# Filler matmuls on the tensor engine in the start-up steps of the first attention phase

A Trainium2 kernel in raw Bass, reviewed for correctness before it was run.

## The reference

~~~python
import numpy as np
import jax
import jax.numpy as jnp
def _softmax(x, axis=-1):
    return jax.nn.softmax(x, axis=axis)
def _gelu(x):
    return jax.nn.gelu(x, approximate=True)
def _silu(x):
    return jax.nn.silu(x)
def _sigmoid(x):
    return jax.nn.sigmoid(x)
def _layernorm(x, axis=-1, eps=1e-05):
    m = jnp.mean(x, axis=axis, keepdims=True)
    v = jnp.var(x, axis=axis, keepdims=True)
    return (x - m) / jnp.sqrt(v + eps)
def _scatter_add(tgt, idx, src, axis=0):
    return tgt.at[idx].add(src)
def _segment_sum(src, seg, n):
    return jax.ops.segment_sum(src, seg, n)
kernel_name = 'mk_xattn_ffn_d2_seqx_r4_0da4d4'
def setup_inputs(seed: int=0):
    np.random.seed(seed)
    _w = jnp.asarray
    def _rec_inputs():
        import jax
        import jax.numpy as jnp
        _rk = jax.random.key(seed)
        x = -0.0002928 + 1 * jax.random.normal(jax.random.fold_in(_rk, 1), (16, 112, 256), jnp.float32)
        _lenS = 112 - jax.random.randint(jax.random.fold_in(_rk, 7), (16,), 0, max(1, 112 // 4) + 1, jnp.int32)
        _lenS2 = 375 - jax.random.randint(jax.random.fold_in(_rk, 8), (16,), 0, max(1, 375 // 4) + 1, jnp.int32)
        _ctx_1024P = jax.random.normal(jax.random.fold_in(_rk, 11), (16, 16, 256), jnp.float32)
        _ctx_1024c = jax.random.dirichlet(jax.random.fold_in(_rk, 511), 0.3 * jnp.ones((16,), jnp.float32), (16, 375))
        _ctx_1024t = jnp.einsum('bsk,bkd->bsd', _ctx_1024c, _ctx_1024P)
        _ctx_1024t = _ctx_1024t * jax.lax.rsqrt(jnp.mean(jnp.square(_ctx_1024t)) + 1e-12) * 0.953939
        ctx_1024 = 1.43633e-05 + 1.0001 * (_ctx_1024t + 0.3 * jax.random.normal(jax.random.fold_in(_rk, 611), (16, 375, 256), jnp.float32))
        return (x, ctx_1024)
    x, ctx_1024 = _rec_inputs()
    def _L0_xattn_setup():
        import jax, jax.numpy as jnp
        import numpy as np
        D, H = (256, 16)
        DH = D // H
        def _split_heads(z):
            b, t, _ = z.shape
            return z.reshape(b, t, H, DH).transpose(0, 2, 1, 3)
        key = jax.random.key(seed)
        ks = jax.random.split(key, 11)
        b, t, ta = (2, 512, 375)
        s = 1.0 / np.sqrt(D)
        return {'x': jax.random.normal(ks[0], (b, t, D), dtype=jnp.float32), 'xa': jax.random.normal(ks[1], (b, ta, D), dtype=jnp.float32), 'Wqkv': jax.random.normal(ks[2], (D, 3 * D), dtype=jnp.float32) * s, 'bqkv': jax.random.normal(ks[3], (3 * D,), dtype=jnp.float32) * 0.01, 'Wqkv_aux': jax.random.normal(ks[4], (D, 3 * D), dtype=jnp.float32) * s, 'bqkv_aux': jax.random.normal(ks[5], (3 * D,), dtype=jnp.float32) * 0.01, 'Wo': jax.random.normal(ks[6], (D, D), dtype=jnp.float32) * s, 'bo': jax.random.normal(ks[7], (D,), dtype=jnp.float32) * 0.01, 'g': jnp.zeros((H,), dtype=jnp.float32)}
    _L0_xattn_all = _L0_xattn_setup()
    _L0_xattn_in = {k: v for k, v in _L0_xattn_all.items() if k in ('Wqkv', 'bqkv', 'Wqkv_aux', 'bqkv_aux', 'Wo', 'bo', 'g')}
    del _L0_xattn_all
    def _L0_ffn_setup():
        import jax, jax.numpy as jnp
        import numpy as np
        B, S, D, F, E = (2, 256, 256, 512, 8)
        key = jax.random.key(seed)
        ks = jax.random.split(key, 6)
        scale = 0.02
        return {'x': jax.random.normal(ks[0], (B, S, D), dtype=jnp.float32), 'W1': jax.random.normal(ks[1], (E, D, F), dtype=jnp.float32) * scale, 'b1': jnp.zeros((E, F), dtype=jnp.float32), 'W2': jax.random.normal(ks[2], (E, F, D), dtype=jnp.float32) * scale, 'b2': jnp.zeros((E, D), dtype=jnp.float32), 'Wr': jax.random.normal(ks[3], (D, E), dtype=jnp.float32) * scale, 'br': jnp.zeros((E,), dtype=jnp.float32)}
    _L0_ffn_all = _L0_ffn_setup()
    _L0_ffn_in = {k: v for k, v in _L0_ffn_all.items() if k in ('W1', 'b1', 'W2', 'b2', 'Wr', 'br')}
    del _L0_ffn_all
    def _L1_xattn_setup():
        import jax, jax.numpy as jnp
        import numpy as np
        D_MODEL = 256
        B, S = (4, 512)
        key = jax.random.key(seed)
        ks = jax.random.split(key, 10)
        s = 1.0 / np.sqrt(D_MODEL)
        return {'k': jax.random.normal(ks[0], (B, S, D_MODEL), jnp.float32), 'v': jax.random.normal(ks[1], (B, S, D_MODEL), jnp.float32), 'q': jax.random.normal(ks[2], (B, S, D_MODEL), jnp.float32), 'Wk': jax.random.normal(ks[3], (D_MODEL, D_MODEL), jnp.float32) * s, 'Wv': jax.random.normal(ks[4], (D_MODEL, D_MODEL), jnp.float32) * s, 'bv': jnp.zeros((D_MODEL,), jnp.float32), 'Wq': jax.random.normal(ks[5], (D_MODEL, D_MODEL), jnp.float32) * s, 'bq': jnp.zeros((D_MODEL,), jnp.float32), 'Wo': jax.random.normal(ks[6], (D_MODEL, D_MODEL), jnp.float32) * s, 'bo': jnp.zeros((D_MODEL,), jnp.float32)}
    _L1_xattn_all = _L1_xattn_setup()
    _L1_xattn_in = {k: v for k, v in _L1_xattn_all.items() if k in ('Wk', 'Wv', 'bv', 'Wq', 'bq', 'Wo', 'bo')}
    del _L1_xattn_all
    def _L1_ffn_setup():
        import jax, jax.numpy as jnp
        import numpy as np
        key = jax.random.key(seed)
        k1, k2, k3, k4 = jax.random.split(key, 4)
        B, T, M = (4, 512, 256)
        E, F = (16, 1024)
        x = jax.random.normal(k1, (B, T, M), dtype=jnp.float32) * 0.02
        Wg = jax.random.normal(k2, (M, E), dtype=jnp.float32) * 0.02
        w1 = jax.random.normal(k3, (E, M, F), dtype=jnp.float32) * 0.02
        w2 = jax.random.normal(k4, (E, F, M), dtype=jnp.float32) * 0.02
        return {'x': x, 'Wg': Wg, 'w1': w1, 'w2': w2}
    _L1_ffn_all = _L1_ffn_setup()
    _L1_ffn_in = {k: v for k, v in _L1_ffn_all.items() if k in ('Wg', 'w1', 'w2')}
    del _L1_ffn_all
    return {'x': x, 'ctx_1024': ctx_1024, 'L0_xattn_Wqkv': _L0_xattn_in['Wqkv'], 'L0_xattn_bqkv': _L0_xattn_in['bqkv'], 'L0_xattn_Wqkv_aux': _L0_xattn_in['Wqkv_aux'], 'L0_xattn_bqkv_aux': _L0_xattn_in['bqkv_aux'], 'L0_xattn_Wo': _L0_xattn_in['Wo'], 'L0_xattn_bo': _L0_xattn_in['bo'], 'L0_xattn_g': _L0_xattn_in['g'], 'L0_ffn_W1': _L0_ffn_in['W1'], 'L0_ffn_b1': _L0_ffn_in['b1'], 'L0_ffn_W2': _L0_ffn_in['W2'], 'L0_ffn_b2': _L0_ffn_in['b2'], 'L0_ffn_Wr': _L0_ffn_in['Wr'], 'L0_ffn_br': _L0_ffn_in['br'], 'L1_xattn_Wk': _L1_xattn_in['Wk'], 'L1_xattn_Wv': _L1_xattn_in['Wv'], 'L1_xattn_bv': _L1_xattn_in['bv'], 'L1_xattn_Wq': _L1_xattn_in['Wq'], 'L1_xattn_bq': _L1_xattn_in['bq'], 'L1_xattn_Wo': _L1_xattn_in['Wo'], 'L1_xattn_bo': _L1_xattn_in['bo'], 'L1_ffn_Wg': _L1_ffn_in['Wg'], 'L1_ffn_w1': _L1_ffn_in['w1'], 'L1_ffn_w2': _L1_ffn_in['w2']}
def reference(x, ctx_1024, L0_xattn_Wqkv, L0_xattn_bqkv, L0_xattn_Wqkv_aux, L0_xattn_bqkv_aux, L0_xattn_Wo, L0_xattn_bo, L0_xattn_g, L0_ffn_W1, L0_ffn_b1, L0_ffn_W2, L0_ffn_b2, L0_ffn_Wr, L0_ffn_br, L1_xattn_Wk, L1_xattn_Wv, L1_xattn_bv, L1_xattn_Wq, L1_xattn_bq, L1_xattn_Wo, L1_xattn_bo, L1_ffn_Wg, L1_ffn_w1, L1_ffn_w2):
    import jax
    import jax.numpy as jnp
    def _L0_xattn_ref(x, xa, Wqkv, bqkv, Wqkv_aux, bqkv_aux, Wo, bo, g):
        import jax, jax.numpy as jnp
        import numpy as np
        D, H = (256, 16)
        DH = D // H
        def _split_heads(z):
            b, t, _ = z.shape
            return z.reshape(b, t, H, DH).transpose(0, 2, 1, 3)
        qkv = x @ Wqkv + bqkv
        qkv_a = xa @ Wqkv_aux + bqkv_aux
        q, k, v = (_split_heads(c) for c in jnp.split(qkv, 3, axis=-1))
        qa, ka, va = (_split_heads(c) for c in jnp.split(qkv_a, 3, axis=-1))
        scale = 1.0 / jnp.sqrt(jnp.float32(DH))
        dots = jnp.einsum('bhqd,bhkd->bhqk', q, k) * scale
        dots_aux = jnp.einsum('bhqd,bhkd->bhqk', q, ka) * scale
        p = jax.nn.softmax(dots, axis=-1)
        pa = jax.nn.softmax(dots_aux, axis=-1)
        h_main = jnp.einsum('bhqk,bhkd->bhqd', p, v)
        h_aux = jnp.einsum('bhqk,bhkd->bhqd', pa, va)
        gate = jax.nn.sigmoid(g).reshape(1, H, 1, 1)
        out = h_main * (1.0 - gate) + h_aux * gate
        b, _, t, _ = out.shape
        out = out.transpose(0, 2, 1, 3).reshape(b, t, H * DH)
        return out @ Wo + bo
    def _L0_ffn_ref(x, W1, b1, W2, b2, Wr, br):
        import jax, jax.numpy as jnp
        import numpy as np
        B, S, D, F, E = (2, 256, 256, 512, 8)
        router_logits = jnp.einsum('bsd,de->bse', x, Wr) + br
        expert_idx = jnp.argmax(router_logits, axis=-1)
        h = jax.nn.relu(jnp.einsum('bsd,edf->ebsf', x, W1) + b1[:, None, None, :])
        y = jnp.einsum('ebsf,efd->ebsd', h, W2) + b2[:, None, None, :]
        onehot = jax.nn.one_hot(expert_idx, E, dtype=x.dtype)
        out = jnp.einsum('ebsd,bse->bsd', y, onehot)
        return out
    def _L1_xattn_ref(k, v, q, Wk, Wv, bv, Wq, bq, Wo, bo):
        import jax, jax.numpy as jnp
        import numpy as np
        D_MODEL = 256
        B, S = (4, 512)
        kp = jnp.einsum('bsd,ed->bse', k, Wk)
        vp = jnp.einsum('bsd,ed->bse', v, Wv) + bv
        qp = jnp.einsum('bsd,ed->bse', q, Wq) + bq
        scale = 1.0 / jnp.sqrt(jnp.float32(kp.shape[-1]))
        scores = jnp.einsum('bqd,bkd->bqk', qp, kp) * scale
        probs = jax.nn.softmax(scores, axis=-1)
        ctx = jnp.einsum('bqk,bkd->bqd', probs, vp)
        return jnp.einsum('bqd,ed->bqe', ctx, Wo) + bo
    def _L1_ffn_ref(x, Wg, w1, w2):
        import jax, jax.numpy as jnp
        import numpy as np
        d = x.shape[-1]
        xr = x.reshape(-1, d)
        S = xr.shape[0]
        E = Wg.shape[1]
        C = (S + E - 1) // E
        gate = jax.nn.softmax(xr @ Wg, axis=-1)
        idx = jnp.argmax(gate, axis=1)
        gates_s = jnp.take_along_axis(gate, idx[:, None], axis=1)[:, 0]
        onehot = jax.nn.one_hot(idx, E, dtype=jnp.int32)
        loc = jnp.sum((jnp.cumsum(onehot, axis=0) - 1) * onehot, axis=1)
        valid = loc < C
        loc_pad = jnp.minimum(loc, C)
        dispatched = jnp.zeros((E, C + 1, d), dtype=x.dtype).at[idx, loc_pad].set(xr)
        dispatched = dispatched[:, :C]
        h = jax.nn.relu(jnp.einsum('ecm,emf->ecf', dispatched, w1))
        expert_out = jnp.einsum('ecf,efm->ecm', h, w2)
        gathered = expert_out[idx, jnp.minimum(loc, C - 1)]
        combined = gathered * (gates_s * valid.astype(x.dtype))[:, None]
        return combined.reshape(x.shape)
    x = x + _L0_xattn_ref(_layernorm(x, axis=-1), ctx_1024, L0_xattn_Wqkv, L0_xattn_bqkv, L0_xattn_Wqkv_aux, L0_xattn_bqkv_aux, L0_xattn_Wo, L0_xattn_bo, L0_xattn_g)
    x = x + _L0_ffn_ref(_layernorm(x, axis=-1), L0_ffn_W1, L0_ffn_b1, L0_ffn_W2, L0_ffn_b2, L0_ffn_Wr, L0_ffn_br)
    x = x + _L1_xattn_ref(ctx_1024, ctx_1024, _layernorm(x, axis=-1), L1_xattn_Wk, L1_xattn_Wv, L1_xattn_bv, L1_xattn_Wq, L1_xattn_bq, L1_xattn_Wo, L1_xattn_bo)
    x = x + _L1_ffn_ref(_layernorm(x, axis=-1), L1_ffn_Wg, L1_ffn_w1, L1_ffn_w2)
    return x
_drawn_inputs = setup_inputs
def setup_inputs(seed=0):
    import zlib
    import numpy as np
    out = dict(_drawn_inputs(seed))
    spreads = {'L0_xattn_g': (0.0, 0.355),
     'L0_ffn_b1': (0.0, 0.298),
     'L0_ffn_b2': (0.0, 0.1),
     'L0_ffn_br': (0.0, 0.1),
     'L1_xattn_bv': (0.0, 0.1),
     'L1_xattn_bq': (0.0, 0.441),
     'L1_xattn_bo': (0.0, 0.1)}
    factors = {'L0_xattn_bqkv': 7.708,
     'L0_xattn_bqkv_aux': 6.291,
     'L0_xattn_bo': 3.888,
     'L1_ffn_Wg': 4.809,
     'L1_ffn_w1': 5.647,
     'L1_ffn_w2': 4.684}
    for name, (base, spread) in spreads.items():
        noise = np.random.default_rng([zlib.crc32(name.encode()), seed]).standard_normal(out[name].shape)
        drawn = base * np.exp(spread * noise) if base else spread * noise
        out[name] = jnp.asarray(drawn.astype(out[name].dtype))
    for name, factor in factors.items():
        out[name] = (out[name] * factor).astype(out[name].dtype)
    return out
~~~

## The kernel before

This version passed the check below.

Parts that the change does not touch are left out, as marked.

~~~python
import math
from contextlib import ExitStack
import concourse.bass as bass
from concourse import mybir
F32 = mybir.dt.float32
BF16 = mybir.dt.bfloat16
I32 = mybir.dt.int32
ALU = mybir.AluOpType
ACT = mybir.ActivationFunctionType
AX = mybir.AxisListType.X
B, T, D = 16, 112, 256
S = 375
H, DH = 16, 16
KC, NC = 125, 3
CHUNKS = ((0, 128), (128, 128), (256, S - 256))
KV = S + T
EPS = 1e-5
TERMS_Q = (0, 0, 1, 0, 2, 1)
TERMS_K = (0, 1, 0, 2, 0, 1)
NT = len(TERMS_Q)
QK = NT * DH
ROWS = QK + 6
HG = 4
P = 128
E0, F0 = 8, 512
ROW_TILES = B * T // P
TILES = ROW_TILES + E0 - 1
E1, F1 = 16, 1024
C1 = (B * T) // E1
N = B * T
REGION = N + P
ROW0 = D + 1
ROW1 = 2 * D + 2
K_WORDS = H * KV // 2
STACK = K_WORDS + H * T // 2
FIRST = 6
FEW = 5
RING = 2 * F1
assert RING == F1 // P * D
CLEAR_FROM = 4
LATE = B - 3
PROBS = 8
# ... lines 43 to 88 left out
def program(nc, a, out):
    with ExitStack() as ctx:
        g = Shared()
        g.nc = nc
        def sb(name, shape, dt=F32, where=ctx):
            return where.enter_context(nc.sbuf_tensor(name, shape, dt))
        def sem(name):
            handle = nc.alloc_semaphore(name=name)
# ... lines 97 to 100 left out
        def dram(name, shape, dt=F32):
            return nc.dram_tensor(name, shape, dt, kind="Internal").ap()
        def keep_busy(to, times):
            for _ in range(times):
                nc.tensor.matmul(to[:, 0:P], g.ident[:, :], g.ident[:, :], start=True, stop=True)
        g.sb, g.sem, g.dram, g.keep_busy = sb, sem, dram, keep_busy
        g.psum = ctx.enter_context(nc.psum_tensor("psum", [P, 8, 512], F32))
        g.bank = [g.psum[:, k, :] for k in range(8)]
# ... lines 109 to 169 left out
def attention0(nc, a, g_):
    sem, dram, psum, bank, xs, ident, ident16 = g_.sem, g_.dram, g_.psum, g_.bank, g_.xs, g_.ident, g_.ident16
    neg_half, eps = g_.neg_half, g_.eps
    with ExitStack() as phase:
# ... lines 174 to 237 left out
        PAD = P + 2 * T
# ... lines 239 to 656 left out
                            constant()
                        dve.wait_ge(s["scored"], n.count(8, k + 1))
                        if k == 0 and (n - 1).real():
                            dve.wait_ge(s["msplit"], n.count(4))
                        pair, h = side(n) + 2 - 2 * (k % 2), 2 * k
                        nc.vector.tensor_reduce(neg_max[:, 0, h:h + 2], psum[0:T, pair:pair + 2, 0:S], AX, ALU.max, negate=True)
                        nc.vector.tensor_reduce(neg_max[:, 1, h:h + 2], psum[0:T, pair:pair + 2, S:KV], AX, ALU.max, negate=True).then_inc(s["max_done"], 1)
                    if (b - 4).real() and not (b - 2).real():
                        if k == 1 and b.c != B + 3:
                            r.stats(dve, b - 4, xs, s["x1_ready"])
                        if k == 5:
                            r.norm(dve, b - 4, xs)
                if (b - 2).real():
                    n = b - 2
                    dve.wait_ge(s["max_done"], n.count(8, 8))
                    if (n - 1).real():
                        dve.wait_ge(s["mt_mm"], n.count())
                    nc.vector.tensor_copy(max_parts[:, :, 0, :], neg_max[:, :, :]).then_inc(s["msplit"], 1)
                    dve.wait_ge(s["msplit"], n.count(4, 1))
                    nc.vector.tensor_tensor(max_rest[:, :, :], neg_max[:, :, :], max_parts[:, :, 0, :], ALU.subtract).then_inc(s["msplit"], 1)
                    dve.wait_ge(s["msplit"], n.count(4, 2))
                    nc.vector.tensor_copy(max_parts[:, :, 1, :], max_rest[:, :, :]).then_inc(s["msplit"], 1)
                    dve.wait_ge(s["msplit"], n.count(4, 3))
                    nc.vector.tensor_tensor(max_parts[:, :, 2, :], max_rest[:, :, :], max_parts[:, :, 1, :], ALU.subtract).then_inc(s["msplit"], 1)
                if (b - 4).real() and (b - 2).real():
                    r.stats(dve, b - 4, xs, s["x1_ready"])
                if (b - 3).real():
                    normalise(b - 3, 0)
                    if b.c == B + 1:
                        r.norm(dve, b - 4, xs)
                    normalise(b - 3, 1)
                if (b - 4).real() and (b - 2).real() and b.c != B + 1:
                    r.norm(dve, b - 4, xs)
                if (b + 1).real() and b.c != 2:
                    ln(b + 1)
                if b.c == 1:
                    gates()
                if (b - 4).real():
                    r.choose(dve, b - 4, r.bias[:, :])
                if b.real():
                    if (b - 1).real():
                        dve.wait_ge(s["low_done"], b.count(2))
                    dve.wait_ge(s["high_done"], b.count(6, 1))
                    rest_k(b, 1)
                if (b - 4).real() and b.c != B + 2:
                    r.place_rows(dve, b - 4)
                    r.place_done(b - 4)
                if b.real():
                    dve.wait_ge(s["high_done"], b.count(6, 5))
                    rest_qk(b)
                    dve.wait_ge(s["high_done"], b.count(6, 6))
                    rest_k(b, 0)
                if b.c == 2:
                    ln(b + 1)
                if b.c == 0:
                    dve.wait_ge(s["rest_done"], 6)
                    dve.wait_ge(s["mid_done"], 1)
                    nc.vector.tensor_copy(k_parts[0][:, 1, :, :], k_rest[:, :, :]).then_inc(s["mid_done"], 1)
                    dve.wait_ge(s["mid_done"], 2)
                    dve.wait_ge(s["low_done"], 1)
                    nc.vector.tensor_tensor(k_parts[0][:, 2, :, :], k_rest[:, :, :], k_parts[0][:, 1, :, :], ALU.subtract).then_inc(s["low_done"], 1)
                    limit()
                if (b - 3).real():
                    n = b - 3
                    dve.wait_ge(s["wo_mm"], n.count(1, 1))
                    dve.wait_ge(s["xc_ready"], n.count(1, 1))
                    row = xs[:, n.at(), :].rearrange("t o d -> t (o d)")
                    nc.vector.tensor_tensor(row, bank[1][0:T, 0:D], row, ALU.add).then_inc(s["x1_ready"], 1)
                if b.c == B + 2:
                    r.stats(dve, b - 3, xs, s["x1_ready"])
                    r.place_rows(dve, b - 4)
                    r.place_done(b - 4)
                    dve.wait_ge(s["b1_mm"], 1)
                    nc.vector.tensor_copy(g_.b1[:, :, :], bank[0][:, 0:E0 * (F0 // P)].rearrange("p (e f) -> p e f", e=E0)).then_inc(s["b1_made"], 1)
                if b.c == B + 1:
                    dve.wait_ge(s["table_made"], 4)
                    dve.wait_ge(s["totals"], 1)
                    nc.vector.tensor_tensor(nexts_i[:, :], bank[2][0:1, 0:E0], table["regions"], ALU.add).then_inc(s["nexts_ready"], 1)
                if b.c == B + 3:
                    lay_out()
            unrolled_steps(dve, step)
        @block.tensor
        def _(pe):
            pe.wait_ge(s["consts"], 6)
            g_.keep_busy(bank[6], 12)
            def turn_bias():
                pe.wait_ge(s["bias_made"], 1)
                for h in range(2):
                    last = nc.tensor.transpose(bank[7][:, 3 * h:3 * h + 3], bias_turned[:, h, :], ident[0:3, 0:3])
                last.then_inc(s["bias_mm"], 1)
            def turn_constants():
                pe.wait_ge(s["bv_mix"], 1)
                for h in range(2):
                    last = nc.tensor.transpose(bank[3][:, h * T:(h + 1) * T], bv_mix[:, h * P:(h + 1) * P], ident[0:T, 0:T])
                last.then_inc(s["bv_mm"], 1)
            def constant_row():
                pe.wait_ge(s["bv_t"], 1)
                pe.wait_ge(s["o_loaded"], 32)
                for h in range(2):
                    last = nc.tensor.matmul(bank[3][0:T, 0:D], bv_t[:, h, :], wo[:, h, :], start=(h == 0), stop=(h == 1))
                last.then_inc(s["c_mm"], 1)
            def turn(n, u):
                pe.wait_ge(s["pv_out"], n.count(2, u + 1))
                for g in range(2):
                    for o in range(2):
                        k = 2 * g + o
                        last = nc.tensor.transpose(bank[6 + u][0:T, k * P:(k + 1) * P], pv[u][:, g, o, :], ident[:, :])
                last.then_inc(s["turned_mm"], 1)
            def turn_back(n, u):
                pe.wait_ge(s["mixed_made"], n.count(2, u + 1))
                nc.tensor.transpose(bank[6 + u][:, 0:T], mixed_rows[:, u, :], ident[0:T, 0:T]).then_inc(s["mixed_mm"], 1)
            def max_scores(n, k):
                if k == 0:
                    pe.wait_ge(s_stack[n.third], n.turn(192, 192, 3))
                    if (n + 1).real():
                        pe.wait_ge(s["rest_done"], n.count(6, 11))
                if k == 1:
                    if (n + 1).real():
                        pe.wait_ge(s["rest_done"], n.count(6, 12))
                    pe.wait_ge(s["v_ready"], n.count(3, 3))
                    if (n - 2).real():
                        pe.wait_ge(s["x1_ready"], (n - 2).count(1, 1))
                if k >= 2:
                    pe.wait_ge(s["max_done"], n.count(8, k - 1))
                for j in range(2):
                    h = 2 * k + j
                    rows = min(P, (H - h) * T)
                    last = nc.tensor.matmul(bank[side(n) + 2 - 2 * (k % 2) + j][0:rows, 0:KV], q_flat[n.third][0:QK, h * T:h * T + rows],
                                            k_stack[n.third][0:QK, h, :], start=True, stop=True)
                last.then_inc(s["scored"], 1)
            def logits(n, k):
                g, c = k // 4, k % 4
                if k < 2 and (n - 2).real():
                    if k == 0:
                        pe.wait_ge(*r.logits_read(n - 2))
                    elif (n - 2).c < LATE:
                        pe.wait_ge(*r.counts_read(n - 2))
                deep = 3 if n.c == B - 1 else 2
                if k >= deep:
                    pe.wait_ge(s["exp_done"], n.count(16, k - deep + 1))
                lo, keys = (S, T) if c == 0 else CHUNKS[c - 1]
                for j in range(4):
                    h = 4 * g + j
                    first = h * KV + lo
                    wide = min(P, H * KV - first)
                    last = nc.tensor.matmul(key_bank(n, k)[0:wide, j * T:(j + 1) * T], k_flat[n.third][:, first:first + wide],
                                            q_stack[n.third][:, h, :], start=True, stop=True)
                last.then_inc(s["logits_mm"], 1)
            def values(n, k):
                g, c = k // 4, k % 4
                pe.wait_ge(s["exp_done"], n.count(16, k + 1))
                if k in (0, 8) and (n - 1).real():
                    pe.wait_ge(s["mixed_ready"], (n - 1).count(2, k // 8 + 1))
                keys, chunk, o = (T, 3, 0) if c == 0 else (CHUNKS[c - 1][1], c - 1, 1)
                for j in range(4):
                    h = 4 * g + j
                    col = (2 * (g % 2) + o) * T
                    last = nc.tensor.matmul(bank[6 + g // 2][32 * j:32 * j + 32, col:col + T], v[n.parity][0:keys, chunk, h, :],
                                            probs[k % PROBS][0:keys, j, :], start=(c <= 1), stop=(c == 0 or c == 3))
                last.then_inc(s["pv_done"], 1)
            def total(n):
                pe.wait_ge(r.s["placing"], n.count(3, 1))
                to = bank[7 if n.c == B - 1 else 2]
                nc.tensor.matmul(to[0:1, 0:E0], r.ones[:, 0:1], g_.acc[1 - n.parity][:, :], start=True, stop=True).then_inc(s["totals"], 1)
            def turn_context(b, h):
                for c, (lo, keys) in enumerate(CHUNKS):
                    last = nc.tensor.transpose(bank[home(b) + 1 + h][:, lo:lo + keys], ctx_in[b.parity][0:keys, c, h * P:(h + 1) * P],
                                               ident[0:keys, 0:keys])
                return last
            def keys_of(b, h):
                for a_ in range(2):
                    last = nc.tensor.matmul(bank[home(b) + (0, 3)[h]][:, 0:S], w_p[:, a_, 2, h, :], ct[b.parity][:, a_, :],
                                            start=(a_ == 0), stop=(a_ == 1))
                last.then_inc(s[f"ka{h}_mm"], 1)
            def first_logits(n):
                if n.c == 0:
                    pe.wait_ge(s["sides_ready"], 16)
                if n.c == 1:
                    pe.wait_ge(s["others_ready"], 32)
                pe.wait_ge(s_mr[n.parity], n.turn(16, 16))
                logits(n, 0)
                logits(n, 1)
            def slots(b):
                n, ahead = b - 3, b - 2
                def keys(first, end):
                    if n.real():
                        for k in range(first, end):
                            logits(n, k)
                def maxima(first, end):
                    if ahead.real():
                        for k in range(first, end):
                            max_scores(ahead, k)
                def sums(first, end):
                    if n.real():
                        for k in range(first, end):
                            values(n, k)
                if n.c == B - 2:
                    first_logits(n)
                if n.c == 0:
                    maxima(0, 2)
                    pe.wait_ge(s["inv_gate_ready"], 9)
                    first_logits(n)
                if n.c == B - 1:
                    keys(2, 4)
                    total(b - 5)
                    for k in range(0, 12, 2):
                        sums(k, k + 2)
                        keys(k + 4, k + 6)
                    sums(12, 16)
                    return
                for half in range(2):
                    l, m, v_ = 2 + 7 * half, 4 * half, 7 * half
                    keys(l, l + 1)
                    if n.c > 0 or half:
                        maxima(m, m + 1)
                    keys(l + 1, l + 2)
                    if n.c > 0 or half:
                        maxima(m + 1, m + 2)
                    keys(l + 2, l + 3)
                    sums(v_, v_ + 3)
                    keys(l + 3, l + 5)
                    maxima(m + 2, m + 4)
                    keys(l + 5, l + 7)
                    sums(v_ + 3, v_ + 7)
                sums(14, 16)
            def values_of(n, c):
                to = 4 if n.c == 0 else 0
                for h in range(2):
                    if c < 2:
                        last = nc.tensor.matmul(bank[to][:, c * D:(c + 1) * D], ct[n.parity][:, h, c * P:(c + 1) * P],
                                                w_aux[:, h, D:2 * D], start=(h == 0), stop=(h == 1))
                    elif c == 2:
                        last = nc.tensor.matmul(bank[to + 1][0:CHUNKS[2][1], 0:D], ct[n.parity][:, h, 2 * P:S], w_aux[:, h, D:2 * D],
                                                start=(h == 0), stop=(h == 1))
                    else:
                        last = nc.tensor.matmul(bank[to + 1][0:T, D:2 * D], xt[n.parity][:, h, :], w_x[:, h, 2 * D:3 * D],
                                                start=(h == 0), stop=(h == 1))
                if c % 2 == 1:
                    last.then_inc(s["v01_mm" if c == 1 else "v23_mm"], 1)
            def queries_of(b, h):
                for o in range(2):
                    for a_ in range(2):
                        last = nc.tensor.matmul(bank[home(b) + 2][:, (2 * h + o) * T:(2 * h + o + 1) * T], w_p[:, a_, 1 - o, h, :],
                                                xt[b.parity][:, a_, :], start=(a_ == 0), stop=(a_ == 1))
                if h == 1:
                    last.then_inc(s["qk_mm"], 1)
            def turn_rows(b):
                for h in range(2):
                    last = nc.tensor.transpose(bank[home(b)][:, h * T:(h + 1) * T], xn[b.parity][:, h * P:(h + 1) * P], ident[0:T, 0:T])
                last.then_inc(s["xt_mm"], 1)
            def turn_maxima(n):
                pe.wait_ge(s["msplit"], n.count(4, 4))
                pe.wait_ge(s["max_done"], n.count(8, 8))
                nc.tensor.transpose(bank[side(n) + 3][0:QK, 256:256 + T // 2].bitcast(BF16), max_parts[:, :, :, :].rearrange("t s k h -> t (s k h)"),
                                    ident16[0:T, 0:T]).then_inc(s["mt_mm"], 1)
            def third_step(b):
                n, v_n = b - 2, b - 1
                pe.wait_ge(s["rest_done"], 6)
                pe.wait_ge(s_ctx[b.parity], b.turn(32, 32))
                turn_context(b, 1)
                pe.wait_ge(s["xn_ready"], b.count(1, 1))
                turn_rows(b)
                turn_context(b, 0).then_inc(s["ct_mm"], 1)
                turn_constants()
                max_scores(n, 0)
                max_scores(n, 1)
                pe.wait_ge(s["xt_ready"], b.count(1, 1))
                values_of(v_n, 0)
                values_of(v_n, 1)
                max_scores(n, 2)
                pe.wait_ge(s["ct_ready"], b.count(2, 1))
                values_of(v_n, 2)
                max_scores(n, 3)
                values_of(v_n, 3)
                max_scores(n, 4)
                constant_row()
                max_scores(n, 5)
                pe.wait_ge(s["c_ready"], 1)
                keys_of(b, 1)
                max_scores(n, 6)
                pe.wait_ge(s["ct_ready"], b.count(2, 2))
                queries_of(b, 0)
                max_scores(n, 7)
                queries_of(b, 1)
                pe.wait_ge(s["v_ready"], v_n.count(3, 1))
                keys_of(b, 0)
                turn_maxima(n)
                g_.keep_busy(bank[6], 5)
            def step(b):
                if b.c == 2:
                    third_step(b)
                    return
                slots(b)
                if b.real():
                    if (b - 2).real():
                        pe.wait_ge(s["max_done"], (b - 2).count(8, 7))
                    pe.wait_ge(s_ctx[b.parity], b.turn(32, 32))
                    turn_context(b, 1)
                if (b - 4).real() and not (b - 2).real():
                    r.turn(pe, b - 4, ident)
                if b.real():
                    pe.wait_ge(s["xn_ready"], b.count(1, 1))
                    if (b - 2).real():
                        pe.wait_ge(s["max_done"], (b - 2).count(8, 8))
                    turn_rows(b)
                    turn_context(b, 0).then_inc(s["ct_mm"], 1)
                    if b.c == 0:
                        turn_bias()
                        g_.keep_busy(bank[6], 3)
                if (b - 2).real():
                    turn_maxima(b - 2)
                if (b - 3).real():
                    turn(b - 3, 0)
                    turn(b - 3, 1)
                    if b.c == B + 2:
                        pe.wait_ge(s["nexts_ready"], 1)
                    if b.c > B:
                        g_.keep_busy(bank[2], 7 if b.c == B + 1 else 2)
                if (b - 1).real():
                    n = b - 1
                    if n.c == 0:
                        pe.wait_ge(s["wv_loaded"], 32)
                    if b.real():
                        pe.wait_ge(s["xt_ready"], b.count(1, 1))
                        pe.wait_ge(s["ct_ready"], b.count(2, 1))
                    else:
                        pe.wait_ge(s["max_done"], (b - 2).count(8, 8))
                    values_of(n, 0)
                    values_of(n, 1)
                    values_of(n, 2)
                    if (b - 4).real():
                        r.turn(pe, b - 4, ident)
                    values_of(n, 3)
                elif (b - 2).real():
                    r.turn(pe, b - 4, ident)
                if (b - 4).real():
                    r.score(pe, b - 4)
                if (b - 3).real():
                    turn_back(b - 3, 0)
                    if b.c > B:
                        g_.keep_busy(bank[2], 2)
                    turn_back(b - 3, 1)
                    if b.c == B + 1:
                        first_logits(b - 2)
                    if b.c > B + 1:
                        g_.keep_busy(bank[2], 2)
                if b.real():
                    pe.wait_ge(s["xt_ready"], b.count(1, 1))
                    pe.wait_ge(s["ct_ready"], b.count(2, 2))
                    if (b - 2).real():
                        pe.wait_ge(s["mt_ready"], (b - 2).count(1, 1))
                    if b.c == 0:
                        pe.wait_ge(s["w_made"], 2)
                    keys_of(b, 1)
                    if b.c == 0:
                        pe.wait_ge(s["w_made"], 6)
                    queries_of(b, 0)
                    if (b - 4).real():
                        r.count(pe, b - 4)
                    queries_of(b, 1)
                if b.real():
                    if (b - 1).real():
                        pe.wait_ge(s["v_ready"], (b - 1).count(3, 1))
                    keys_of(b, 0)
                if b.real() and (b - 2).real():
                    first_logits(b - 2)
                if (b - 3).real():
                    n = b - 3
                    if (b - 1).real():
                        pe.wait_ge(s["v_ready"], (b - 1).count(3, 3))
                    pe.wait_ge(s["mixed_ready"], n.count(2, 2))
                    for h in range(2):
                        last = nc.tensor.matmul(bank[1][0:T, 0:D], mixed[:, h, :], wo[:, h, :], start=(h == 0), stop=(h == 1))
                    last.then_inc(s["wo_mm"], 1)
                if (b - 4).real() and not b.real():
                    if b.c == B + 3:
                        g_.keep_busy(bank[6], 4)
                    if b.c == B + 1:
                        pe.wait_ge(s["mt_ready"], B)
                    r.count(pe, b - 4)
                    if b.c == B:
                        g_.keep_busy(bank[2], 4)
                    if b.c == B + 2:
                        pe.wait_ge(g_.s_b1, 16)
                        nc.tensor.transpose(bank[0][:, 0:E0 * (F0 // P)], g_.b1_rows[:, :], ident[0:E0 * (F0 // P), 0:E0 * (F0 // P)]).then_inc(s["b1_mm"], 1)
                        g_.keep_busy(bank[4], 8)
                    if b.c == B + 3:
                        total(b - 4)
                        g_.keep_busy(bank[4], 24)
            unrolled_steps(pe, step)
def batch_routing(nc, g, phase, experts, region, tag, scores, scored, counts, acc, expd=None, deep=2):
    def sb(name, shape, dt=F32):
        return g.sb(f"{tag}_{name}", shape, dt, phase)
    r = Shared()
    r.number = sb("number", [T, B])
    r.down = sb("down", [T, experts])
    r.before = sb("before", [T, T], BF16)
    r.ones = sb("ones", [T, T], BF16)
    r.logits = sb("logits", [T, experts])
    r.best = sb("best", [T, 1])
    r.cand = sb("cand", [T, experts])
    r.first = sb("first", [T, 1])
    r.onehot = sb("onehot", [T, experts], BF16)
    r.mine = sb("mine", [T, experts])
    r.over = sb("over", [T, 1])
    r.start = sb("start", [T, 1])
    r.place = sb("place", [T, 1])
    r.place_i = [sb(f"place_i{p}", [T, 1], I32) for p in range(deep)]
    def place(n):
        return n.parity if deep == 2 else n.quarter
    s = {n: g.sem(f"{tag}_{n}") for n in "made steps chosen started counted placed placing over pool_turns".split()}
    scattered = [g.sem(f"{tag}_scattered{p}") for p in range(deep)]
    r.s, r.scattered = s, scattered
    CHOICE, PLACING = 4, 3
    def constants(pool):
        nc.gpsimd.iota(r.number[:, :], [[T, B]], base=0, channel_multiplier=1,
                       allow_small_or_imprecise_dtypes=True).then_inc(s["made"], 1)
        nc.gpsimd.iota(r.down[:, :], [[-1, experts]], base=experts, channel_multiplier=0,
                       allow_small_or_imprecise_dtypes=True).then_inc(s["made"], 1)
        nc.gpsimd.memset(r.ones[:, :], 1.0).then_inc(s["made"], 1)
        nc.gpsimd.memset(r.before[:, :], 1.0).then_inc(s["made"], 1)
        pool.wait_ge(s["made"], 4)
        nc.gpsimd.affine_select(out=r.before[:, :], in_=r.before[:, :], compare_op=ALU.is_gt, fill=0.0, base=0,
                                pattern=[[1, T]], channel_multiplier=-1).then_inc(s["made"], 1)
        nc.gpsimd.memset(acc[0][:, :], 0.0).then_inc(s["made"], 1)
        pool.wait_ge(s["made"], 6)
    def choose_negated(dve, n):
        if not n.looped() and n.c == 0:
            dve.wait_ge(s["made"], 6)
        dve.wait_ge(scored, n.count(1, 1))
        if (n - 1).real():
            dve.wait_ge(expd, (n - 1).count(1, 1))
        nc.vector.tensor_reduce(r.best[:, :], scores(n), AX, ALU.min).then_inc(s["steps"], 1)
        dve.wait_ge(s["steps"], n.count(3, 1))
        nc.vector.scalar_tensor_tensor(out=r.cand[:, :], in0=scores(n), scalar=r.best[:, :], in1=r.down[:, :],
                                       op0=ALU.is_le, op1=ALU.mult).then_inc(s["steps"], 1)
        dve.wait_ge(s["steps"], n.count(3, 2))
        nc.vector.tensor_reduce(r.first[:, :], r.cand[:, :], AX, ALU.max).then_inc(s["steps"], 1)
        dve.wait_ge(s["steps"], n.count(3, 3))
        nc.vector.tensor_scalar(r.onehot[:, :], r.down[:, :], r.first[:, :], None, ALU.is_equal).then_inc(s["chosen"], 1)
        nc.vector.tensor_scalar(r.start[:, :], r.first[:, :], -float(region), float(experts * region), ALU.mult, ALU.add).then_inc(s["started"], 1)
    def choose(dve, n, bias):
        if not n.looped() and n.c == 0:
            dve.wait_ge(s["made"], 6)
        dve.wait_ge(scored, n.count(1, 1))
        nc.vector.tensor_tensor(r.logits[:, :], scores(n), bias, ALU.add).then_inc(s["steps"], 1)
        dve.wait_ge(s["steps"], n.count(CHOICE, 1))
        nc.vector.tensor_reduce(r.best[:, :], r.logits[:, :], AX, ALU.max).then_inc(s["steps"], 1)
        dve.wait_ge(s["steps"], n.count(CHOICE, 2))
        nc.vector.scalar_tensor_tensor(out=r.cand[:, :], in0=r.logits[:, :], scalar=r.best[:, :], in1=r.down[:, :],
                                       op0=ALU.is_ge, op1=ALU.mult).then_inc(s["steps"], 1)
        dve.wait_ge(s["steps"], n.count(CHOICE, 3))
        nc.vector.tensor_reduce(r.first[:, :], r.cand[:, :], AX, ALU.max).then_inc(s["steps"], 1)
        dve.wait_ge(s["steps"], n.count(CHOICE, 4))
        nc.vector.tensor_scalar(r.onehot[:, :], r.down[:, :], r.first[:, :], None, ALU.is_equal).then_inc(s["chosen"], 1)
        nc.vector.tensor_scalar(r.start[:, :], r.first[:, :], -float(region), float(experts * region), ALU.mult, ALU.add).then_inc(s["started"], 1)
    def count(pe, n):
        pe.wait_ge(s["chosen"], n.count(1, 1))
        if (n - 1).real():
            pe.wait_ge(s["placing"], (n - 1).count(PLACING, 2))
        nc.tensor.matmul(counts(n), r.before[:, :], r.onehot[:, :], start=True, stop=False)
        nc.tensor.matmul(counts(n), r.ones[:, :], acc[n.parity][:, :], start=False, stop=True).then_inc(s["counted"], 1)
    def place_rows(dve, n, limit=None):
        dve.wait_ge(s["counted"], n.count(1, 1))
        nc.vector.tensor_tensor(acc[1 - n.parity][:, :], acc[n.parity][:, :], r.onehot[:, :], ALU.add).then_inc(s["placing"], 1)
# ... lines 1122 to 1207 left out
def ffn0(nc, a, g):
    bank = g.bank
    K2 = F0 // P
    with ExitStack() as phase:
# ... lines 1212 to 1215 left out
        with ExitStack() as tiles:
# ... lines 1217 to 1233 left out
            with block:
# ... lines 1235 to 1349 left out
                def _(pe):
                    def transpose_in(j):
# ... lines 1352 to 1356 left out
                        last.then_inc(s["x_mm"], 1)
                    g.keep_busy(bank[7], 13)
                    transpose_in(Item(0, 0, TILES))
                    g.keep_busy(bank[7], 2)
                    pe.wait_ge(g.s_w2, 16 * E0)
                    def step(j):
# ... lines 1363 to 1412 left out
                    setup()
                    g.keep_busy(bank[0], 8)
def attention1(nc, a, out, g):
    bank, xs, ident = g.bank, g.xs, g.ident
    with ExitStack() as phase:
# ... lines 1418 to 1446 left out
        with block:
# ... lines 1448 to 1629 left out
            def _(pe):
# ... lines 1631 to 1637 left out
                def step(b):
                    if not b.looped() and b.c in (1, 2):
                        g.keep_busy(bank[7], 3)
                    if b.real():
                        pe.wait_ge(s["xn2"], b.count(1, 1))
# ... lines 1643 to 1680 left out
                    if (b - 3).real():
                        n = b - 3
                        if n.c == B - 1:
                            g.keep_busy(bank[0], 9)
                        pe.wait_ge(s["xn3"], n.count(1, 1))
                        if (n - 1).real():
# ... lines 1687 to 1700 left out
                    if (b - 4).real():
                        if b.real():
                            pe.wait_ge(s["q"], b.count(2, 2))
                        elif b.c == B + 3:
                            g.keep_busy(bank[0], 5)
                        r.count(pe, b - 4)
                    if (b - 3).real():
# ... lines 1708 to 1715 left out
                        last.then_inc(s["logits_mm"], 1)
                g.keep_busy(bank[0], 10)
                attention_steps(pe, step)
                g.keep_busy(bank[0], 22)
def load_w(nc, sp, a, g, e, which):
    k = e.quarter
# ... lines 1722 to 1727 left out
def ffn1(nc, a, out, g):
    bank = g.bank
    KF = F1 // P
# ... lines 1731 to 1734 left out
    with ExitStack() as experts:
# ... lines 1736 to 1741 left out
        with block:
# ... lines 1743 to 1822 left out
            def _(pe):
                def transpose_in(e):
# ... lines 1825 to 1829 left out
                    last.then_inc(s["x_mm"], 1)
                g.keep_busy(bank[0], 5)
                transpose_in(Item(0, 0, E1, 4))
                g.keep_busy(bank[0], 2)
                LEAD = 2
                def up(e, f):
# ... lines 1836 to 1867 left out
def kernel(**inputs):
# ... lines 1869 to 1873 left out
    for name, value in inputs.items():
        array = np.ascontiguousarray(value)
        arrays[f"in_{name}"] = array
        args[name] = nc.dram_tensor(f"in_{name}", array.shape, mybir.dt.from_np(array.dtype), kind="ExternalInput").ap()
    out = nc.dram_tensor("out", (B, T, D), F32, kind="ExternalOutput").ap()
# ... lines 1879 to 1881 left out
~~~

## The change

The tensor engine stands idle twice while the first attention phase fills its pipeline: in the third step, before the first maximum scores, and in the fourth, before the first logits. Its clock falls back when it idles. The change issues identity-by-identity matmuls there, nine into bank 2 after `turn_constants()` and three into bank 6 before the wait on `inv_gate_ready`. Their results are never used; they only keep the clock up for the real matmuls that follow.

~~~diff
--- before.py
+++ after.py
@@ -853,8 +853,9 @@
                 if n.c == B - 2:
                     first_logits(n)
                 if n.c == 0:
                     maxima(0, 2)
+                    g_.keep_busy(bank[6], 3)
                     pe.wait_ge(s["inv_gate_ready"], 9)
                     first_logits(n)
                 if n.c == B - 1:
                     keys(2, 4)
@@ -917,8 +918,9 @@
                 pe.wait_ge(s["xn_ready"], b.count(1, 1))
                 turn_rows(b)
                 turn_context(b, 0).then_inc(s["ct_mm"], 1)
                 turn_constants()
+                g_.keep_busy(bank[2], 9)
                 max_scores(n, 0)
                 max_scores(n, 1)
                 pe.wait_ge(s["xt_ready"], b.count(1, 1))
                 values_of(v_n, 0)
~~~

## The check

The check is the build for the chip, then a run in the instruction-level simulator with its race detector on. The run must end, and the outputs must be finite and agree with the reference within bounds. The ways it can end:

A. it passes
B. a data race: two accesses to the same memory (SBUF, PSUM or DRAM) that nothing orders, a PSUM bank conflict among them
C. a semaphore race: a wait that different increments can meet, or an increment or clear that is not ordered with a wait and can change what the wait sees
D. deadlock or hang: instructions wait on each other for ever, whether the build finds the cycle, the simulator stops, or the run times out
E. NaN or inf turns up in an output or on the way
F. wrong values: finite, but they differ from the reference by more than the check allows
G. a read of memory that was never written or still holds another tile's data, or an access out of bounds
H. the build refuses the kernel: no space, an operand or instruction that the hardware rules do not allow, or a check of the builder such as low-precision accumulation
I. the chip stops the program with an error

## The review, before the run

`keep_busy` issues `nc.tensor.matmul(to[:, 0:P], g.ident[:, :], g.ident[:, :], start=True, stop=True)`. Each call overwrites 128 fp32 columns on all 128 partitions of the named bank. It has no wait and no increment, so semaphore counts are unchanged and no new cycle of waits can arise. `ident` is long since built, shapes are legal, and the output stays inside one bank. What remains is who else owns those columns.

**Bank map.** `home` and `side` are in lines left out, but the waits fix them.
- The third step (b = 2) scores item 0. `max_scores(0, 0)` writes `side(0)+2` and `side(0)+3` directly after `turn_constants()` has filled bank 3, with no wait on `bv_t`. So `side(0)` cannot be 0.
- `values_of` for item 0 goes to banks 4 and 5, and `max_scores(n, 1)` waits for `v_ready` before it takes `side`, `side+1`. So `side(0)` is 4, banks 4 to 7.
- `pe.wait_ge(s["rest_done"], 6)` opens `third_step`, so item 2 takes over item 0's banks.
- `xt_ready` is awaited before `values_of(1, 0)` writes bank 0. `c_ready` frees bank 3 before `keys_of(b, 1)` writes `home+3`. `v_ready` frees bank 0 before `keys_of(b, 0)`. So `home(2)` is 0.

**Bank 6, three matmuls at n.c == 0.** Its previous contents are the scores of `max_scores(0, 6)`. `turn_maxima(0)` waits `max_done` for all 8, so the vector engine has read them, and the existing `g_.keep_busy(bank[6], 5)` already relies on that. In between, `maxima(0, 2)` for item 1 writes banks 0 to 3. The transposed maxima sit in bank 7. The next owner is `values(0, 0)`, later on the same in-order engine and starting its own group. Safe.

**Bank 2, nine matmuls in `third_step`.** This place deserves the least trust. `turn_context(b, 1)` writes `bank[home(b) + 1 + h]` = `bank[0 + 1 + 1]` = bank 2, columns 0 to 374. `ct_mm` is raised only a few lines later, by `turn_context(b, 0).then_inc(s["ct_mm"], 1)`. Another engine must then copy banks 1 and 2 into `ct`.

The tensor engine meanwhile runs `turn_constants()`, whose only wait is `bv_mix`, and then writes bank 2 columns 0:128. Those are exactly the first chunk of the turned context, `CHUNKS[0] = (0, 128)`.

The tensor engine first learns of these copies at `pe.wait_ge(s["ct_ready"], b.count(2, 1))`, before bank 1 is reused. It waits for the second at `b.count(2, 2)`, right before `queries_of(b, 0)` reuses bank 2. Both waits stand after the filler. So the copy out of bank 2 and the filler's write have no order between them.

If the filler lands first, `ct[0][:, 1, 0:128]` for item 2 becomes an identity block, which spoils its keys and values. If they overlap, it is a tensor-engine write against a read in one bank and quadrant; the Trainium skill's PSUM page calls that a collision the hardware does not arbitrate.

One escape exists: `bv_mix` could be raised by the copying engine after its copies of item 2. That producer is not shown. The bias mix depends on the gates, which the vector engine makes at `b.c == 1`, so it most likely precedes item 2's copies. The later waits on `ct_ready` also suggest that no earlier point covers them.

**Other points.** `start=True` clears the written-bits of bank 2, but no accumulation group is open there. `queries_of` starts its own groups later. The filler's numbers are finite, so NaN is unlikely. Bank 3's constants are untouched.

Chances: A 0.13, B 0.78, C 0.01, D 0.01, E 0.01, F 0.04, G 0.01, H 0.01, I 0.00.

Forecast: B

## The result

The version failed with a data race.

~~~text
PsumBankConflict: PSUM bank conflict (core 0): Activation READ(psum) and the earlier PE WRITE(psum) both use PSUM bank 2, partitions 0-31, and nothing orders them: the earlier instruction is PE instruction #84 and engine Activation is only synchronized with PE instructions through #73. Two engines may not access one 2048-byte PSUM bank within the same 32-partition quadrant at the same time, reads included and whether or not their bytes overlap (here partitions 0-127 on PE and 0-127 on Activation): the bank is one single-ported RAM per partition and the hardware does not arbitrate. On trn2 the NEFF runs to completion and NRT reports TRAINIUM_NC_ERROR_TYPE_PSUM_COLLISION (NRT_EXEC_COMPLETED_WITH_ERR, code 1004), a colliding read can return corrupted data and a colliding Activation or DVE write is mostly dropped; measured for every pairing of a PE write, an Activation read or write and a DVE read or write in one block, clean across quadrants and across banks. Order the two with a semaphore wait, or put them on different banks. (neuron-cc's scheduler fences such pairs, in a pass concourse does not run; Tile serializes the accesses to each PSUM bank.)
Prior Instruction I-4266 :  PE Matmult out=[dt.float32@psum_set+1024:[[4096, 128], [1, 128]]] in=[dt.float32@ident_set:[[128, 128], [1, 128]], dt.float32@ident_set:[[128, 128], [1, 128]]] start_tensor_calc=True stop_tensor_calc=True tile_size=(128, 128) tile_position=(0, 0) 
Current Instruction I-1099 : ACT TensorCopy out=[dt.float32@rings_set+6087:[[16384, 128], [1, 375]]] in=[dt.float32@psum_set+1024:[[4096, 128], [1, 375]]]  update:S[ct_ready]++1
~~~

## The repair

A later version passed the same check. Against the failing version:

~~~diff
--- before.py
+++ after.py
@@ -912,20 +912,20 @@
                                     ident16[0:T, 0:T]).then_inc(s["mt_mm"], 1)
             def third_step(b):
                 n, v_n = b - 2, b - 1
                 pe.wait_ge(s["rest_done"], 6)
                 pe.wait_ge(s_ctx[b.parity], b.turn(32, 32))
                 turn_context(b, 1)
                 pe.wait_ge(s["xn_ready"], b.count(1, 1))
                 turn_rows(b)
                 turn_context(b, 0).then_inc(s["ct_mm"], 1)
+                g_.keep_busy(bank[3], 9)
                 turn_constants()
-                g_.keep_busy(bank[2], 9)
                 max_scores(n, 0)
                 max_scores(n, 1)
                 pe.wait_ge(s["xt_ready"], b.count(1, 1))
                 values_of(v_n, 0)
                 values_of(v_n, 1)
                 max_scores(n, 2)
                 pe.wait_ge(s["ct_ready"], b.count(2, 1))
                 values_of(v_n, 2)
                 max_scores(n, 3)
~~~

## Why

**The fault.** The added line `g_.keep_busy(bank[2], 9)` in `third_step` writes a bank whose contents another engine has still to read.

`third_step` runs only at b = 2. `turn_context(b, 1)` there puts half of the turned context into `bank[home(b) + 1 + h]`. The message confirms bank 2: the copy reads `psum_set+1024`, which is 2 × 512 fp32, over 375 columns, the length of the context.

**Order on the tensor engine.**
1. `turn_context(b, 1)` writes bank 2, columns 0:375.
2. `turn_rows(b)` and `turn_context(b, 0).then_inc(s["ct_mm"], 1)` follow.
3. `turn_constants()` waits on `bv_mix` and does two transposes into bank 3.
4. Nine fillers write bank 2, columns 0:128, on all partitions.
5. `pe.wait_ge(s["ct_ready"], b.count(2, 1))` comes several calls later.

The ScalarE copy out of bank 2 carries `update:S[ct_ready]++1`. The first tensor-engine wait on that semaphore for this item is step 5, after the fillers, so it cannot hold them back. The `bv_mix` wait in step 3 does not order the pair either, since the tool finds them unordered.

From the other side, ScalarE is synchronised with PE instructions only through #73. The distance to #84 is 11: two transposes and nine fillers. This fits #73 as the matmul that raises `ct_mm` and #84 as the ninth filler, if waits carry no number. The numbering is not shown, so this is a fit and not a proof. The named operands, `ident` by `ident` into 128 columns of bank 2, identify a filler in any case.

**The repair.** It drops `g_.keep_busy(bank[2], 9)` and puts `g_.keep_busy(bank[3], 9)` before `turn_constants()`. Both halves of the edit matter.
- The bank change removes the conflict. In the rest of `third_step`, nothing but `queries_of` then writes bank 2 after the context is turned, and that comes after `ct_ready` has reached `b.count(2, 2)`.
- The move protects bank 3. `turn_constants()` transposes into `bank[3]`, columns 0:2T = 0:224. Fillers left behind it would overwrite columns 0:128 of that result after `bv_mm` was raised. Ahead of it, they are overwritten in program order by the same engine, and a reader that waits for `bv_mm` comes after them too.

The moved fillers no longer stand behind the `bv_mix` wait. That bank 3 is already free there rests on earlier waits such as `rest_done`, whose increments are in lines left out; the repaired version passed with the race detector on. This is a cure: the disputed bank is no longer written early.

The other added line, `g_.keep_busy(bank[6], 3)`, is unchanged in the passing version and has nothing to do with the fault.

**Not settled.** The tool stopped at the conflict, so no output values are shown. Which of the two `ct_ready` increments belongs to bank 2's copy is not shown, but both waits stand after the fillers. Another cure, a wait for `ct_ready` to reach `b.count(2, 2)` before the bank 2 fillers, was not run.

## On a chip

It could do harm; which of the two accesses comes first on a chip is not shown. The Trainium skill's PSUM page says that a matmul write and a ScalarE read in the same bank and quadrant at the same time are not arbitrated, raise a collision error and mostly give the reader wrong data. By the code, fillers that finish before the copy starts would instead leave an identity block in columns 0:128 of that context half, with no error; neither was run on a chip.

## The review in hindsight

The review forecast B and named the right line, bank and pair of accesses. The deciding step was to evaluate `bank[home(b) + 1 + h]` as bank 2 and then to look for the first tensor-engine wait that covers its copy: "Both waits stand after the filler."

Its one open escape, that `bv_mix` might be raised after the copies, depended on lines left out. The message closes it, because nothing orders the pair.

One step is looser than it reads. The review pairs the first `ct_ready` count with bank 1's copy and the second with bank 2's, which the banks reused behind those waits suggest and no printed line states; the message shows only that bank 2's copy raises `ct_ready`. In `third_step`, `keys_of(b, 1)` reads both halves of `ct` before the wait for the second count, behind a wait on `c_ready` whose increment is not shown, so the pairing stays an inference. The forecast did not depend on it.

## What to carry to other kernels

A matmul issued only to keep the clock up is still a PSUM write, and it needs a bank that is free at that point in program order. For each one, find every result or open accumulation group still held in that bank, and the waits that prove its readers have finished; if such a wait stands later in the stream and no earlier one covers it, the filler races a reader that has already been signalled, and ahead of that signal it can destroy the result or the open group. The shape that passed here places the filler just before the same engine overwrites those columns; it still needs a bank that earlier waits have already freed, which has to be checked. After such a matmul is moved, check both neighbours: the result it might destroy, and the wait it no longer stands behind.
